# A change to a kernel

A Trainium2 kernel in raw Bass. Each change is traced through the code before it is run; then its result is given, and at the end why.

## The inputs

From the reference program:

~~~python
kernel_name = 'mk_xattn_ffn_d1_seqx_r4_da2e3f'
~~~

The reference program's inputs, by name, type and shape:

~~~text
x: float32 [4, 512, 256]
ctx_1024: float32 [4, 512, 256]
L0_xattn_Wq: float32 [256, 256]
L0_xattn_bq: float32 [256]
L0_xattn_Wk: float32 [256, 256]
L0_xattn_bk: float32 [256]
L0_xattn_Wv: float32 [256, 256]
L0_xattn_bv: float32 [256]
L0_xattn_Wg: float32 [256, 256]
L0_xattn_bg: float32 [256]
L0_xattn_Wo: float32 [256, 256]
L0_xattn_bo: float32 [256]
L0_ffn_gate_w: float32 [256, 8]
L0_ffn_base_wgu: float32 [256, 1408]
L0_ffn_base_wd: float32 [704, 256]
L0_ffn_exp_wgu: float32 [8, 256, 1408]
L0_ffn_exp_wd: float32 [8, 704, 256]
~~~

## The kernel

This version passes the check below. Parts that the changes do not touch are left out, as marked.

~~~python
from contextlib import ExitStack
import concourse.bass as bass
from concourse import mybir
F32 = mybir.dt.float32
F32R = mybir.dt.float32r
I32 = mybir.dt.int32
ALU = mybir.AluOpType
ACT = mybir.ActivationFunctionType
X = mybir.AxisListType.X
ds = bass.ds
P = 128
BATCH, NTOK, D = 4, 512, 256
T = BATCH * NTOK
KD = D // P
HEADS, HDIM = 16, 16
GH = HEADS // 2
SEG = 256
NSEG = T // SEG
UNITS = NSEG + BATCH
PAIRS = GH // 2
LN_EPS = 1e-5
F = 704
FB = 6
FSZ = [P] * (F // P) + [F % P]
E = 8
TOPK = 2
JOBS = T * TOPK // SEG + E - 1
COLS = 2 * (JOBS + 1)
ROWS = T + SEG
BIG = 3.0e38
def build(nc, x, ctx_in, Wq, bq, Wk, bk, Wv, bv, Wg, bg, Wo, bo, gate_w, base_wgu, base_wd,
# ... lines 32 to 35 left out
    out_seg = out[0:T, :].rearrange("(s p a) d -> s p (a d)", p=P, a=2)
    xn_seg = xn_tab[0:T, :].rearrange("(s p a) d -> s p (a d)", p=P, a=2)
    es = ExitStack()
    with es:
        def sb(name, shape, dt=F32, where=None):
            return (where or es).enter_context(nc.sbuf_tensor(name, shape, dt))
        def ps(name, shape=(P, 512), where=None):
            return (where or es).enter_context(nc.psum_tensor(name, list(shape), F32))
        starts = []
        def sem(name, start=0):
            made = es.enter_context(nc.semaphore(name))
            starts.append((made, start))
            return made
        def at(waited, count):
            return count + next(n for made, n in starts if made is waited)
        x_all = sb("x_all", [P, NSEG, 2 * D])
        ident = sb("ident", [P, P])
        headmask = sb("headmask", [P, GH])
# ... lines 54 to 59 stand in the diff
        wg_s = sb("wg_s", [P, KD, D])
        wo_s = sb("wo_s", [P, KD, D])
        gw_s = sb("gw_s", [P, KD, E])
        bias_s = sb("bias_s", [P, 3, 2])
# ... lines 64 to 66 left out
        gT = sb("gT", [P, UNITS * SEG])
        attn = sb("attn", [P, UNITS * SEG])
# ... lines 69 to 71 left out
        veps = [sb(f"veps{h}", [P, 2]) for h in range(2)]
        rstd = [sb(f"rstd{h}", [P, 2]) for h in range(2)]
        raw_gu0 = sb("raw_gu0", [P, KD, 2 * F])
        raw_d0 = sb("raw_d0", [P, FB, D])
        logits = sb("logits", [P, 2 * NSEG, E])
# ... lines 77 to 80 left out
        qT = sb("qT", [P, UNITS * SEG], where=early)
        kT = sb("kT", [P, UNITS * SEG], where=early)
        v_all = sb("v_all", [P, UNITS * 2, P], where=early)
        km = [sb(f"km{r}", [P, 2, SEG], where=early) for r in range(PAIRS)]
        qs = [sb(f"qs{h}", [P, SEG], where=early) for h in range(2)]
        vpad = [sb(f"vpad{h}", [P, 2, GH, P], where=early) for h in range(2)]
# ... lines 87 to 89 left out
        rsum = [sb(f"rsum{h}", [P, 2, GH], where=early) for h in range(2)]
        rinv = [sb(f"rinv{h}", [P, 2, GH], where=early) for h in range(2)]
        rexp = [sb(f"rexp{h}", [P, 2, GH, HDIM], where=early) for h in range(2)]
# ... lines 93 to 96 left out
        shared = ExitStack()
        x2h = sb("x2h", [P, NSEG, KD, SEG], F32R, where=shared)
        x2l = sb("x2l", [P, NSEG, KD, SEG], F32R, where=shared)
        shared.close()
# ... lines 101 to 117 left out
        NT = 2 * NSEG
        desc = sb("desc", [P, E])
        k256 = sb("k256", [P, T // SEG])
        jcol = sb("jcol", [1, JOBS + 1])
        rowid = sb("rowid", [P, TOPK, NT])
        spare = sb("spare", [P, JOBS + 1, 2])
        iota = sb("iota", [P, P])
        m1 = sb("m1", [P, TOPK, NT])
        eq = sb("eq", [P, NT, E])
        fi = sb("fi", [P, NT])
        sel = sb("sel", [P, TOPK, NT, E])
        l2 = sb("l2", [P, NT, E])
        wexp = sb("wexp", [P, 3, NT])
        wts = sb("wts", [P, TOPK, NT])
        member = sb("member", [P, NT, E])
        scan = [sb(f"scan{r}", [P, NT, E]) for r in range(2)]
        ntile = sb("ntile", [P, E, T // SEG])
        tiles = sb("tiles", [P, E])
        tend = [sb(f"tend{r}", [P, E]) for r in range(2)]
        pos = sb("pos", [P, NT, E])
        poss = sb("poss", [P, TOPK, NT])
        posi = sb("posi", [P, 3, TOPK, NT], I32)
        posf = sb("posf", [P, 2, TOPK, NT])
        jobe = sb("jobe", [1, JOBS + 1, E])
        jobf = sb("jobf", [1, JOBS + 1])
        jobi = sb("jobi", [1, JOBS + 1], I32)
# ... lines 144 to 149 left out
        zero = sb("zero", [P, 2, D])
        bank = [ps(f"bank{n}") for n in range(8)]
        ld_w = sem("ld_w")
# ... lines 153 to 156 left out
        consts = sem("consts")
        dv = sem("dv")
        gp = sem("gp")
        var_rdy = sem("var_rdy")
        rstd_rdy = sem("rstd_rdy")
        xn_rdy = sem("xn_rdy")
        xt_ps = sem("xt_ps", 2)
        ct_ps = sem("ct_ps", 2)
        xt_ev = sem("xt_ev", 1)
# ... lines 166 to 171 stand in the diff
        s_ps = sem("s_ps", 9)
        m_rdy = sem("m_rdy")
        p_rdy = sem("p_rdy", 4)
        t_ps = sem("t_ps", 3)
# ... lines 176 to 178 left out
        rt_ps = sem("rt_ps", 2)
# ... lines 180 to 184 left out
        x1_rdy = sem("x1_rdy", 2)
# ... lines 186 to 190 left out
        x2h_rdy, x2l_rdy = sem("x2h_rdy", 2), sem("x2l_rdy", 2)
        ld_gu = [sem(f"ld_gu{h}") for h in range(2)]
        ld_d = [sem(f"ld_d{h}") for h in range(2)]
        wh_rdy, wl_rdy = sem("wh_rdy"), sem("wl_rdy")
# ... lines 195 to 213 left out
        def alone(eng):
            eng.sem_inc(passed, 1)
        def view(t, *shape):
            pat = {2: "p (a b) -> p a b", 3: "p (a b c) -> p a b c"}[len(shape)]
            n = 1
            for k in shape:
                n *= k
# ... lines 221 to 226 stand in the diff
        @block.sync
        def _(sp):
            def load_ctx(s, h):
                sp.dma_start(ctx_s[h][:, :], ctx_seg[s]).then_inc(ld_c[h], 16)
# ... lines 231 to 236 stand in the diff
                    sp.sem_inc(made, start)
            with sp.Fori(1, NSEG // 2) as i:
                for h in range(2):
                    sp.wait_ge(ld_c[h], 16 * i)
                    alone(sp)
                    sp.wait_ge(ct_ps, at(ct_ps, 2 * i + (h - 1)))
                    load_ctx(2 * i + h, h)
            def load_gu(h, w):
                sp.dma_start(raw_gu[h][:, :, :], w.rearrange("(k p) f -> p k f", p=P)).then_inc(ld_gu[h], 16)
# ... lines 246 to 251 left out
            with sp.Fori(0, NSEG // 2) as i:
                for h in range(2):
                    sp.wait_ge(xn2_rdy, 2 * i + (h + 1))
                    alone(sp)
                    sp.wait_ge(xn2_st[h], at(xn2_st[h], 16 * i))
                    sp.dma_start(xn_seg[2 * i + h], xn[h][:, :, :].rearrange("p a d -> p (a d)")).then_inc(xn2_st[h], 16)
            sp.wait_ge(consts, 2)
            sp.dma_start(xn_tab[T:ROWS, :].rearrange("(a p) d -> p a d", a=2), zero[:, :, :]).then_inc(zero_st, 16)
            sp.dma_start(out[T:ROWS, :].rearrange("(a p) d -> p a d", a=2), zero[:, :, :]).then_inc(zero_st, 16)
            def expert_of(j):
                return ds(sp.value_load(jobi[0:1, ds(j, 1)], min_val=0, max_val=E - 1), 1)
            def expert_gu(j, h):
                sp.wait_ge(wl_rdy, FB * j)
                alone(sp)
                load_gu(h, exp_wgu[expert_of(j), :, :].rearrange("u k f -> (u k) f"))
            def expert_d(j, h):
                sp.wait_ge(wdl_rdy, FB * j)
                alone(sp)
                load_d(h, exp_wd[expert_of(j), :, :].rearrange("u k n -> (u k) n"))
            def store(s, h, n):
                sp.wait_ge(y_rdy, at(y_rdy, s + 1))
                alone(sp)
# ... lines 274 to 278 left out
            sp.wait_ge(wl_rdy, FB)
# ... lines 280 to 282 left out
            with sp.Fori(1, NSEG // 2 - 1) as i:
# ... lines 284 to 291 left out
            with sp.Fori(1, JOBS // 2) as i:
# ... lines 293 to 296 left out
            expert_d(JOBS - 1, 0)
            for h, n in enumerate((JOBS // 2 + 1, JOBS // 2)):
                sp.wait_ge(ld_gu[h], raw_loads(h, n))
# ... lines 300 to 303 left out
            for a in range(2):
                sp.wait_ge(scat[a], at(scat[a], 16 * JOBS))
            sp.wait_ge(zero_st, 32)
        @block.gpsimd
        def _(pool):
            n = [0]
            def step(ins):
                n[0] += 1
                ins.then_inc(gp, 1)
                pool.wait_ge(gp, n[0])
            step(pool.memset(ident[:, :], 0.0))
            step(pool.affine_select(out=ident[:, :], in_=ident[:, :], compare_op=ALU.not_equal, fill=1.0,
                                    base=0, pattern=[[-1, P]], channel_multiplier=1))
            step(pool.memset(headmask[:, :], 1.0))
            step(pool.affine_select(out=headmask[:, :], in_=headmask[:, :], compare_op=ALU.is_ge, fill=0.0,
                                    base=0, pattern=[[-HDIM, GH]], channel_multiplier=1))
# ... lines 320 to 325 stand in the diff
                                    base=0, pattern=[[1, P]], channel_multiplier=-1))
# ... lines 327 to 373 stand in the diff
            def token_low2(s, h):
                pool.wait_ge(x2h_rdy, at(x2h_rdy, s + 1))
                alone(pool)
# ... lines 377 to 397 stand in the diff
                pool.wait_ge(xn2_st[h], at(xn2_st[h], 16 * (NSEG // 2)))
            def gather(j, h):
                pool.wait_ge(tj_ps, at(tj_ps, j))
                alone(pool)
                pool.tensor_copy(slot_g[:, :], toki[:, ds(2 * j, 2)]).then_inc(sg_cp, 1)
                pool.wait_ge(sg_cp, j + 1)
                alone(pool)
                for a in range(2):
                    pool.indirect_dma_start(xg[h][:, a, :], None, xn_tab[:, :],
                                            bass.IndirectOffsetOnAxis(slot_g[:, a:a + 1], 0)).then_inc(gath[h][a], 16)
            def scatter(j, h, first=False):
                if not first:
                    for a in range(2):
                        pool.wait_ge(scat[a], 16 * j)
                    alone(pool)
                pool.tensor_copy(slot_s[:, :], toki[:, ds(2 * j, 2)]).then_inc(ss_cp, 1)
                pool.wait_ge(ss_cp, at(ss_cp, j + 1))
                pool.wait_ge(y_rdy, at(y_rdy, j + (NSEG + 1)))
                alone(pool)
                for a in range(2):
                    pool.indirect_dma_start(out[:, :], bass.IndirectOffsetOnAxis(slot_s[:, a:a + 1], 0),
                                            y_s[h][:, a, :], None, compute_op=ALU.add).then_inc(scat[a], 16)
            def expert_job(j, h, n, last=False, previous="job"):
                if not last:
# ... lines 422 to 425 left out
                if previous:
                    scatter(j - 1, 1 - h, first=previous == "first")
                if not last:
# ... lines 429 to 431 left out
            expert_job(0, 0, 1, previous=None)
            for h in range(2):
                pool.wait_ge(out_st[h], at(out_st[h], 16 * (NSEG // 2)))
            expert_job(1, 1, 1, previous="first")
            expert_job(2, 0, 2)
            with pool.Fori(1, JOBS // 2 - 1) as i:
                expert_job(2 * i + 1, 1, i + 1)
                expert_job(2 * i + 2, 0, i + 2)
            expert_job(JOBS - 2, 1, JOBS // 2)
            expert_job(JOBS - 1, 0, JOBS // 2 + 1, last=True)
            scatter(JOBS - 1, 0)
        @block.scalar
        def _(sc):
            loads = [(w_s[:, :, :], w.rearrange("(k p) o -> p k o", p=P)) for w_s, w in
                     ((wq_s, Wq), (wk_s, Wk), (wg_s, Wg), (wv_s, Wv), (wo_s, Wo), (gw_s, gate_w))]
            for n, b in enumerate((bq, bk, bg)):
                for ob in range(2):
                    loads.append((bias_s[:, n, ob:ob + 1], b[ob * P:(ob + 1) * P].rearrange("(p u) -> p u", u=1)))
# ... lines 450 to 456 stand in the diff
            def input_tile(s, h):
                sc.wait_ge(xt_ps, at(xt_ps, s + 1))
                sc.wait_ge(v_ps, at(v_ps, s - 1))
                sc.activation(xT[h][:, :, :], view(bank[0], KD, SEG), ACT.Copy).then_inc(xt_ev, 1)
            def projected(s):
                g0, g1 = ds(SEG * s, SEG), ds(T + P * s, P)
                sc.wait_ge(q_ps, s + 1)
                sc.activation(qT[:, g0], bank[2][:, 0:SEG], ACT.Identity, bias=bias_m[:, 0, 0:1], scale=0.25)
                sc.activation(qT[:, g1], bank[2][:, SEG:SEG + P], ACT.Identity, bias=bias_m[:, 0, 1:2],
                              scale=0.25).then_inc(q_ev, 1)
                sc.wait_ge(g_ps1, s + 1)
                sc.activation(gT[:, g0], bank[4][:, 0:SEG], ACT.Exp, bias=bias_m[:, 1, 0:1], scale=-1.0)
                sc.activation(gT[:, g1], bank[4][:, SEG:SEG + P], ACT.Exp, bias=bias_m[:, 1, 1:2],
                              scale=-1.0).then_inc(ge_ev, 1)
            input_tile(0, 0)
            with sc.Fori(0, NSEG // 2 - 1) as i:
# ... lines 473 to 478 left out
            def exps(g, h, hp):
                r = g % 2 if isinstance(g, int) else hp % 2
                sc.wait_ge(t_ps, at(t_ps, 2 * g - 2))
                for qb in range(2):
                    sc.wait_ge(m_rdy, 2 * g + (qb + 1))
                    for k in range(2):
                        last = sc.activation(prob[r][:, qb, k, :], view(bank[2 * r + qb], 2, SEG)[:, k, :],
                                             ACT.Exp, bias=nmax[r][:, qb, k:k + 1],
                                             accum_out=rsum[h][:, qb, 2 * hp + k:2 * hp + k + 1])
                    last.then_inc(p_rdy, 1)
            def evacuate(g, hp):
                r = hp % 2
# ... lines 491 to 493 left out
            def attend(i, last_units=False):
                for c in range(2 * PAIRS):
# ... lines 496 to 500 left out
                    if c % PAIRS == PAIRS - 1:
                        h = c // PAIRS
                        sc.wait_ge(rt_ps, at(rt_ps, 2 * i + (h + 1)))
# ... lines 504 to 514 left out
            def attention_tile(s, h):
                sc.wait_ge(xo_ps, at(xo_ps, s - 1))
                sc.activation(ag[h][:, 0:SEG], attn[:, ds(SEG * s, SEG)], ACT.Copy)
                sc.activation(ag[h][:, SEG:SEG + P], attn[:, ds(P * s + T, P)], ACT.Copy).then_inc(ag_rdy, 1)
            def tokens2(s, h):
# ... lines 520 to 523 left out
                sc.activation(x2h[:, ds(s, 1), :, :].rearrange("p u k t -> p (u k) t"),
                              view(bank[2 + h], KD, SEG), ACT.Copy).then_inc(x2h_rdy, 1)
            sc.wait_ge(gated, UNITS)
# ... lines 527 to 553 left out
            def weigh(j, h):
                sc.wait_ge(dn_ps, at(dn_ps, FB * j + FB * (NSEG + 1)))
                sc.wait_ge(ss_cp, at(ss_cp, j))
                for a in range(2):
                    ins = sc.activation(y_s[h][:, a, :], view(bank[4 + h], 2, D)[:, a, :], ACT.Copy,
                                        scale=tokf[:, 1, ds(2 * j + a, 1)])
                ins.then_inc(y_rdy, 1)
            def mlp(m, j=None, h=None, n=None, n_next=1, own=True, following=True, previous=True):
                for fb in range(FB):
                    silu(m, fb)
                    if fb:
                        act_high(m, fb - 1)
                    if j is None:
                        continue
                    if fb < 3 and own:
                        split_down(j, h, fb + 3)
                    if fb == 2 and previous:
                        weigh(j - 1, 1 - h)
                    if fb >= 3 and following:
                        if fb == 3:
                            sc.wait_ge(ld_d[1 - h], raw_loads(1 - h, n_next, 32))
                        split_down(j + 1, 1 - h, fb - 3)
                        if fb == 4:
                            token_high(j + 1, 1 - h)
                act_high(m, FB - 1)
            for s in range(2):
                mlp(s)
# ... lines 581 to 583 left out
            with sc.Fori(2, NSEG - 1) as s:
                mlp(s)
            mlp(NSEG - 1, -1, 1, own=False, previous=False)
            mlp(NSEG, 0, 0, n_next=1, previous=False)
            for h in range(2):
                sc.wait_ge(out_st[h], at(out_st[h], 16 * (NSEG // 2)))
            with sc.Fori(0, JOBS // 2 - 1) as i:
                mlp(2 * i + (NSEG + 1), 2 * i + 1, 1, n_next=i + 2)
                mlp(2 * i + (NSEG + 2), 2 * i + 2, 0, n_next=i + 2)
            mlp(NSEG + JOBS - 2, JOBS - 2, 1, n_next=JOBS // 2 + 1)
            mlp(NSEG + JOBS - 1, JOBS - 1, 0, following=False)
            weigh(JOBS - 1, 0)
# ... lines 596 to 602 stand in the diff
                        last = pe.transpose(dst[:, kd * SEG + a * P:kd * SEG + (a + 1) * P],
                                            src[:, a, kd * P:(kd + 1) * P], ident[:, :])
                return last
            def input_tiles(s, h, n):
# ... lines 607 to 612 left out
            def project(s, bk, w, src, done, free):
                pe.wait_ge(free, at(free, s))
                for n, (c0, t0) in enumerate(((0, 0), (SEG, P))):
                    for kd in range(KD):
                        last = pe.matmul(bank[bk][:, c0:c0 + SEG - t0], w[:, kd, n * P:(n + 1) * P],
                                         src[:, kd, t0:SEG], start=(kd == 0), stop=(kd == KD - 1))
                last.then_inc(done, 1)
            def projections(s, h):
                pe.wait_ge(xt_ev, at(xt_ev, s + 1))
                project(s, 2, wq_s, xT[h], q_ps, q_ev)
                project(s, 4, wg_s, xT[h], g_ps1, ge_ev)
                pe.wait_ge(ct_ev, at(ct_ev, s + 1))
                project(s, 3, wk_s, cT[h], k_ps, k_ev)
                pe.wait_ge(v_ev, at(v_ev, s))
                for a in range(2):
                    n = P if a == 0 else D
                    for kd in range(KD):
                        last = pe.matmul(bank[5][:, a * D:a * D + n], cT[h][:, kd, a * P:(a + 1) * P],
                                         wv_s[:, kd, 0:n], start=(kd == 0), stop=(kd == KD - 1))
                last.then_inc(v_ps, 1)
            input_tiles(0, 0, 1)
            with pe.Fori(0, NSEG // 2 - 1) as i:
# ... lines 635 to 640 left out
            def scores(g, u, h, hp):
                if hp == 0:
                    pe.wait_ge(qs_rdy, u + 1)
                pe.wait_ge(km_rdy, g + 1)
                for qb in range(2):
                    pe.wait_ge(p_rdy, at(p_rdy, 2 * g + (qb - 3)))
                    pe.matmul(bank[2 * (hp % 2) + qb][:, :], qs[h][:, qb * P:(qb + 1) * P],
                              km[hp][:, :, :].rearrange("p k t -> p (k t)"), start=True, stop=True).then_inc(s_ps, 1)
            def transpose_probs(g, hp):
                pe.wait_ge(p_rdy, at(p_rdy, 2 * g + 2))
                for k in range(2):
                    pe.wait_ge(pt_ev[k], at(pt_ev[k], g))
                    for kb in range(2):
                        for qb in range(2):
                            last = pe.transpose(bank[4 + k][:, kb * SEG + qb * P:kb * SEG + (qb + 1) * P],
                                                prob[hp % 2][:, qb, k, kb * P:(kb + 1) * P], ident[:, :])
                    last.then_inc(t_ps, 1)
            def values(g, u, h, hp):
                if hp == 0:
                    pe.wait_ge(vp_rdy, u + 1)
                    pe.wait_ge(o_ev, at(o_ev, u))
                for k in range(2):
                    pe.wait_ge(pt_ev[k], at(pt_ev[k], g + 1))
                    for kb in range(2):
                        last = pe.matmul(bank[6][:, 0:SEG], vpad[h][:, kb, 2 * hp + k, :], pT[hp % 2][k][:, kb, :],
                                         start=(hp == 0 and k == 0 and kb == 0),
                                         stop=(hp == PAIRS - 1 and k == 1 and kb == 1))
                last.then_inc(pv_ps, 1)
                if hp == PAIRS - 1:
                    pe.wait_ge(rexp_rdy, u + 1)
                    pe.wait_ge(rts_rdy, at(rts_rdy, u))
                    for qb in range(2):
                        last = pe.transpose(bank[7][:, qb * P:(qb + 1) * P],
                                            rexp[h][:, qb, :, :].rearrange("p g c -> p (g c)"), ident[:, :])
                    last.then_inc(rt_ps, 1)
            def attend(i, last_units=False):
                for c in range(2 * PAIRS):
                    g = 8 * i + c
                    if not (last_units and c + 2 >= 2 * PAIRS):
                        n = c + 2
                        scores(g + 2, 2 * i + n // PAIRS, (n // PAIRS) % 2, n % PAIRS)
# ... lines 682 to 687 stand in the diff
            with pe.Fori(0, UNITS // 2 - 1) as i:
                attend(i)
            attend(UNITS // 2 - 1, True)
            def out_project(s, h):
                pe.wait_ge(ag_rdy, s + 1)
                pe.wait_ge(x1_rdy, at(x1_rdy, s - 1))
                xo = view(bank[h], 2, D)
                even, odd, group1 = (ag[h][:, c * P:(c + 1) * P] for c in range(3))
                pe.matmul(xo[:, 0, :], even, wo_s[:, 0, :], start=True, stop=True)
# ... lines 697 to 707 stand in the diff
                    for kd in range(KD):
                        last = pe.matmul(bank[7][:, ds(2 * E * s + a * E, E)], x2T[h][:, kd, a * P:(a + 1) * P],
                                         gw_s[:, kd, :], start=(kd == 0), stop=(kd == KD - 1))
                last.then_inc(lg_ps, 1)
            for h in range(2):
                out_project(h, h)
            with pe.Fori(0, NSEG // 2 - 1) as i:
                for h in range(2):
                    router_logits(2 * i + h, h)
            for h in range(2):
                router_logits(NSEG - 2 + h, h, next_one=False)
            def up(m, fb, high, low):
                sz = FSZ[fb]
                for n, (t, free, done) in enumerate(((0, sg_rdy, g_ps), (1, a_rdy, u_ps))):
                    pe.wait_ge(free, at(free, FB * m + (fb - 1)))
                    alone(pe)
                    o = bank[2 * n + fb % 2][0:sz, 0:SEG]
                    f0 = t * F + fb * P
                    for kd in range(KD):
                        pe.matmul(o, wh_gu[:, kd, f0:f0 + sz], high(kd), start=(kd == 0), stop=False)
                        pe.matmul(o, wh_gu[:, kd, f0:f0 + sz], low(kd), start=False, stop=False)
                        last = pe.matmul(o, wl_gu[:, kd, f0:f0 + sz], high(kd), start=False, stop=(kd == KD - 1))
                    last.then_inc(done, 1)
            def down(m, fb, h):
# ... lines 732 to 737 left out
                for a in range(2):
# ... lines 739 to 743 left out
                    last = pe.matmul(y[:, a, :], act_l[0:sz, fb, t], wh_d[0:sz, fb, :], start=False,
                                     stop=(fb == FB - 1 and a == 1), skip_group_check=True)
                last.then_inc(dn_ps, 1)
            def mlp(m, h, high, low, previous=True, each=None, job=None):
                for fb in range(FB):
                    if job is not None:
                        pe.wait_ge(wl_rdy, FB * job + (FB + fb + 1))
                    up(m, fb, high, low)
                    if fb >= 2:
                        if job is not None:
                            pe.wait_ge(wdl_rdy, FB * job + (FB + fb - 1))
                        down(m, fb - 2, h)
                    elif previous:
                        if job is not None and previous != "shared":
                            pe.wait_ge(wdl_rdy, FB * job + (fb + 5))
# ... lines 759 to 769 stand in the diff
                    mem = member[:, :, :].rearrange("p t e -> p (t e)")
                    pe.matmul(bank[7][:, 0:P], tri[:, :], mem, start=True, stop=True)
                    pe.matmul(bank[7][:, P:2 * P], ones[:, :], mem, start=True, stop=True).then_inc(pre_ps, 1)
            slots = bank[7][:, 0:2 * COLS]
            def place_tokens(s):
                def each(fb):
# ... lines 776 to 779 left out
                return each
# ... lines 781 to 785 left out
            def expert_job(j, h, n_next=None, previous=True):
                def each(fb):
                    if fb == 3 and n_next is not None:
# ... lines 789 to 797 stand in the diff
                      skip_group_check=True).then_inc(hot_ps, 1)
            with pe.Fori(1, 3) as i:
                for h in range(2):
                    shared(2 * i + h, h, each=place_tokens(2 * i + h))
            shared(NSEG - 2, 0)
            shared(NSEG - 1, 1, each=lambda fb: job_tokens(0, 0, 1) if fb == 3 else None)
            expert_job(0, 0, 1, previous="shared")
            with pe.Fori(0, JOBS // 2 - 1) as i:
                expert_job(2 * i + 1, 1, i + 2)
                expert_job(2 * i + 2, 0, i + 2)
            expert_job(JOBS - 2, 1, JOBS // 2 + 1)
            expert_job(JOBS - 1, 0)
            for fb in (FB - 2, FB - 1):
                pe.wait_ge(wdl_rdy, FB * JOBS + (fb + 1))
                down(NSEG + JOBS - 1, fb, 0)
        @block.vector
        def _(ve):
# ... lines 815 to 820 left out
            def step(ins):
                mark(ins)
                chained()
            def loop_of(i, per):
                chain.update(i=i, per=per, at=chain["n"])
            def loop_end(count):
                assert chain["n"] - chain["at"] == chain["per"], (chain, "per")
                chain["n"] += chain["per"] * (count - 1)
                chain.update(i=0, per=0)
            def variance(src, h, done):
                alone(ve)
# ... lines 832 to 834 left out
                alone(ve)
# ... lines 836 to 838 left out
                ve.tensor_scalar(veps[h][:, :], mv[h][:, :, 1], LN_EPS, None, ALU.add).then_inc(done, 1)
            def normalise(src, h, done):
                for a in range(2):
                    last = ve.tensor_scalar(xn[h][:, a, :], src[:, a, :], mv[h][:, a, 0:1], rstd[h][:, a:a + 1],
                                            ALU.subtract, ALU.mult)
                last.then_inc(done, 1)
            def seg_rows(s):
                return x_all[:, ds(s, 1), :].rearrange("p u (a d) -> p (u a) d", a=2)
# ... lines 847 to 850 left out
            def norm(s, h):
                ve.wait_ge(rstd_rdy, s + 1)
                ve.wait_ge(xt_ps, at(xt_ps, s - 1))
                normalise(seg_rows(s), h, xn_rdy)
            def keys(s):
                ve.wait_ge(k_ps, s + 1)
# ... lines 857 to 871 stand in the diff
                ve.tensor_tensor(v_all[:, ds(2 * s, 2), :], pv[:, :, 0:P],
                                 bv_b[:, 0:P].unsqueeze(1).to_broadcast([P, 2, P]), ALU.add)
                ve.tensor_tensor(v_all[:, ds(2 * NSEG + s, 1), :].rearrange("p u f -> p (u f)"), pv[:, 1, P:D],
                                 bv_b[:, P:D], ALU.add).then_inc(v_ev, 1)
            def project_steps(s, h, ahead=2):
                if ahead >= 1:
# ... lines 878 to 887 stand in the diff
                variance(seg_rows(h), h, var_rdy)
            for h in range(2):
                norm(h, h)
            context_tile(0, 0)
            ve.wait_ge(ld_x2, 16)
            with ve.Fori(0, NSEG // 2 - 1) as i:
# ... lines 894 to 899 left out
            def maxima(g, hp):
                for qb in range(2):
                    ve.wait_ge(s_ps, at(s_ps, 2 * g + (qb + 1)))
                    ve.tensor_reduce(nmax[hp % 2][:, qb, :], view(bank[2 * (hp % 2) + qb], 2, SEG), X, ALU.max,
                                     negate=True).then_inc(m_rdy, 1)
            def evacuate(g, hp):
                ve.wait_ge(t_ps, at(t_ps, 2 * g + 1))
                ve.wait_ge(pv_ps, at(pv_ps, g - 1))
                ve.tensor_copy(pT[hp % 2][0][:, :, :], view(bank[4], 2, SEG)).then_inc(pt_ev[0], 1)
            def attend(i, last_units=False):
                for c in range(2 * PAIRS):
                    g = 8 * i + c
                    h = c // PAIRS
                    u = 2 * i + h
                    if not (last_units and c + 2 >= 2 * PAIRS):
                        maxima(g + 2, (c + 2) % PAIRS)
                    if not (last_units and c + 1 >= 2 * PAIRS):
                        evacuate(g + 1, (c + 1) % PAIRS)
                    if c % PAIRS == PAIRS - 2:
                        ve.wait_ge(p_rdy, at(p_rdy, 2 * g + 4))
                        step(ve.reciprocal(rinv[h][:, :, :], rsum[h][:, :, :]))
                        ve.tensor_copy(rexp[h][:, :, :, :], rinv[h][:, :, :].unsqueeze(3).to_broadcast([P, 2, GH, HDIM]))\
                            .then_inc(rexp_rdy, 1)
                    if c % PAIRS == PAIRS - 1:
                        ve.wait_ge(rts_rdy, at(rts_rdy, u + 1))
                        ve.tensor_tensor(attn[:, ds(SEG * u, SEG)], bank[6][:, 0:SEG], rts[h][:, :],
                                         ALU.mult).then_inc(o_ev, 1)
# ... lines 927 to 932 stand in the diff
            with ve.Fori(0, UNITS // 2 - 1) as i:
                loop_of(i, 2)
                attend(i)
            loop_end(UNITS // 2 - 1)
            attend(UNITS // 2 - 1, True)
            def high_up(m, r, fb):
                ve.tensor_copy(gu(wh_gu, fb), gu(raw_gu[r], fb)).then_inc(wh_rdy, 1)
            def low_up(m, r, fb):
# ... lines 941 to 951 stand in the diff
                ve.tensor_tensor(seg_rows(s), seg_rows(s), view(bank[h], 2, D), ALU.add).then_inc(x1_rdy, 1)
                ve.wait_ge(x1_rdy, at(x1_rdy, s + 1))
                variance(seg_rows(s), h, var2)
# ... lines 955 to 961 left out
            with ve.Fori(0, NSEG // 2 - 1) as i:
                loop_of(i, 8)
                for h in range(2):
                    residual1(2 * i + (h + 1), 1 - h)
                    norm2(2 * i + h, h, i)
            loop_end(NSEG // 2 - 1)
# ... lines 968 to 973 stand in the diff
            def top(c, src):
                step(ve.tensor_reduce(m1[:, c, :], src, X, ALU.max))
                step(ve.tensor_tensor(eq[:, :, :], src, over_e(m1[:, c, :]), ALU.is_equal))
                step(ve.tensor_tensor(eq[:, :, :], eq[:, :, :], by_e, ALU.mult))
                step(ve.tensor_reduce(fi[:, :], eq[:, :, :], X, ALU.max))
                step(ve.tensor_tensor(sel[:, c, :, :], by_e, over_e(fi[:, :]), ALU.is_equal))
            def route_top():
                ve.wait_ge(lg_ps, at(lg_ps, NSEG))
                step(ve.tensor_copy(logits[:, :, :], view(bank[7], 2 * NSEG, E)))
                ve.wait_ge(consts, 2)
                top(0, logits[:, :, :])
            def route_second():
                step(ve.scalar_tensor_tensor(out=l2[:, :, :], in0=sel[:, 0, :, :], scalar=-BIG, in1=logits[:, :, :],
                                             op0=ALU.mult, op1=ALU.add))
                top(1, l2[:, :, :])
                ve.tensor_tensor(wexp[:, 0, :], m1[:, 1, :], m1[:, 0, :], ALU.subtract).then_inc(dif_rdy, 1)
                ve.tensor_tensor(member[:, :, :], sel[:, 0, :, :], sel[:, 1, :, :], ALU.add).then_inc(m_in, 1)
            def route_weights():
                ve.wait_ge(ex_rdy, 1)
                step(ve.tensor_scalar(wexp[:, 2, :], wexp[:, 1, :], 1.0, None, ALU.add))
                step(ve.reciprocal(wts[:, 0, :], wexp[:, 2, :]))
                step(ve.tensor_tensor(wts[:, 1, :], wts[:, 0, :], wexp[:, 1, :], ALU.mult))
            def route_counts():
                ve.wait_ge(pre_ps, 1)
                step(ve.tensor_copy(scan[0][:, :, :], view(bank[7], 2, NT, E)[:, 1, :, :]))
                step(ve.tensor_copy(pos[:, :, :], view(bank[7], 2, NT, E)[:, 0, :, :]))
                step(ve.tensor_tensor(pos[:, :, :], pos[:, :, :], scan[0][:, :, :], ALU.subtract))
                r, d = 0, 1
                while d < NT:
                    step(ve.tensor_copy(scan[1 - r][:, 0:d, :], scan[r][:, 0:d, :]))
                    step(ve.tensor_tensor(scan[1 - r][:, d:NT, :], scan[r][:, d:NT, :], scan[r][:, 0:NT - d, :], ALU.add))
                    r, d = 1 - r, 2 * d
                step(ve.tensor_tensor(pos[:, :, :], pos[:, :, :], scan[r][:, :, :], ALU.add))
            def route_jobs():
                step(ve.tensor_tensor(ntile[:, :, :], scan[(NT.bit_length() - 1) % 2][:, NT - 1, :].unsqueeze(2).to_broadcast([P, E, T // SEG]),
                                      k256[:, :].unsqueeze(1).to_broadcast([P, E, T // SEG]), ALU.is_gt))
                step(ve.tensor_reduce(tiles[:, :], ntile[:, :, :], X, ALU.add))
                step(ve.tensor_copy(tend[0][:, :], tiles[:, :]))
                r, d = 0, 1
                while d < E:
# ... lines 1014 to 1021 left out
            def route_places():
# ... lines 1023 to 1035 left out
                ve.sem_inc(pre_ev, 1)
# ... lines 1037 to 1039 left out
            def one_hot(s, c):
# ... lines 1041 to 1045 left out
                ve.tensor_scalar(val[c % 4][:, 1, :], iota[:, 0:COLS], col_of[:, k], wt_of[:, k],
                                 ALU.is_equal, ALU.mult).then_inc(hot_rdy, 1)
            def gate(m, fb):
# ... lines 1049 to 1053 left out
                ve.tensor_tensor(act[fb % 2][0:sz, :], sg[fb % 2][0:sz, :], bank[2 + fb % 2][0:sz, 0:SEG],
                                 ALU.mult).then_inc(a_rdy, 1)
# ... lines 1056 to 1069 left out
            def residual(s, h, n):
                ve.wait_ge(dn_ps, at(dn_ps, FB * s + FB))
                ve.wait_ge(out_st[h], at(out_st[h], 16 * n - 16))
                ve.tensor_tensor(y_s[h][:, :, :], seg_rows(s), view(bank[4 + h], 2, D), ALU.add).then_inc(y_rdy, 1)
# ... lines 1074 to 1077 left out
            def mlp(m, each=lambda fb: None, job=None, h=None, n_next=None):
                for fb in range(FB):
                    gate(m, fb)
                    if fb:
                        act_low(m, fb - 1)
                    if n_next is not None:
                        if fb == 0:
                            ve.wait_ge(ld_gu[1 - h], raw_loads(1 - h, n_next))
                        high_up(job + 2, 1 - h, fb)
                        if fb:
                            low_up(job + 2, 1 - h, fb - 1)
                        if fb == 4:
                            token_low(job + 1, 1 - h)
                    each(fb)
                act_low(m, FB - 1)
                if n_next is not None:
                    low_up(job + 2, 1 - h, FB - 1)
            def hot_and_residual(s, h, n):
                def each(fb):
# ... lines 1097 to 1132 left out
~~~

## The check

Each version is built for the chip and then run in the instruction-level simulator with its race detector on. The run must end, and the outputs must be finite and agree with the reference within bounds. A version can fail by a data race, a semaphore race, a deadlock, NaN or inf, wrong values, a read of memory that it has not written, or a refusal by the build. The simulator fills memory that was never written with NaN and refuses most reads of bytes that still belong to an earlier tile.

## Change 1, to the kernel above

~~~diff
--- before.py
+++ after.py
@@ -54,6 +54,7 @@
         ones = sb("ones", [P, P])
         tri = sb("tri", [P, P])
         halves = sb("halves", [P, 2])
+        minus1 = sb("minus1", [P, 1])
         wq_s = sb("wq_s", [P, KD, D])
         wk_s = sb("wk_s", [P, KD, D])
         wv_s = sb("wv_s", [P, KD, D])
@@ -166,6 +167,7 @@
         ct_ev = sem("ct_ev", 1)
         q_ps, k_ps, g_ps1, v_ps = sem("q_ps"), sem("k_ps"), sem("g_ps1"), sem("v_ps", 2)
         q_ev, k_ev, ge_ev, v_ev = sem("q_ev", 1), sem("k_ev", 1), sem("ge_ev", 1), sem("v_ev", 1)
+        gate_sum = sem("gate_sum")
         gate_rdy = sem("gate_rdy")
         bm_rdy = sem("bm_rdy")
         qs_rdy, vp_rdy, km_rdy = sem("qs_rdy"), sem("vp_rdy"), sem("km_rdy")
@@ -221,6 +223,7 @@
             return t[:, 0:n].rearrange(pat, **dict(zip("abc", shape)))
         def gu(t, fb):
             return t[:, :, :].rearrange("p k (t f) -> p k t f", t=2)[:, :, :, fb * P:fb * P + FSZ[fb]]
+        WEIGHT_LOADS = 14
         HOT = 8
         def raw_loads(h, n, size=16):
             return size * n + (size if h == 0 else 0)
@@ -231,6 +234,7 @@
             for h in range(2):
                 sp.dma_start(x_all[:, h, :], x_seg[h]).then_inc(ld_x[h], 16)
                 load_ctx(h, h)
+            sp.wait_ge(ld_w, 16 * WEIGHT_LOADS)
             sp.dma_start(x_all[:, 2:NSEG, :], x_seg[2:NSEG].rearrange("s p d -> p s d")).then_inc(ld_x2, 16)
             for made, start in starts:
                 if start:
@@ -320,6 +324,7 @@
             step(pool.affine_select(out=headmask[:, :], in_=headmask[:, :], compare_op=ALU.is_ge, fill=0.0,
                                     base=HDIM - 1, pattern=[[HDIM, GH]], channel_multiplier=-1))
             step(pool.memset(halves[:, :], -0.5))
+            step(pool.memset(minus1[:, :], -1.0))
             step(pool.memset(ones[:, :], 1.0))
             step(pool.memset(tri[:, :], 1.0))
             step(pool.affine_select(out=tri[:, :], in_=tri[:, :], compare_op=ALU.is_gt, fill=0.0,
@@ -327,47 +332,62 @@
             for h in range(2):
                 step(pool.memset(vpad[h][:, :, :, :], 0.0))
             pool.sem_inc(consts, 1)
-            with pool.Fori(0, NSEG // 2) as i:
-                for h in range(2):
-                    pool.wait_ge(var_rdy, 2 * i + (h + 1))
-                    pool.tensor_tensor(rstd[h][:, :], veps[h][:, :], halves[:, :], ALU.pow).then_inc(rstd_rdy, 1)
+            def rsqrt1(s, h):
+                pool.wait_ge(var_rdy, s + 1)
+                pool.tensor_tensor(rstd[h][:, :], veps[h][:, :], halves[:, :], ALU.pow).then_inc(rstd_rdy, 1)
+            def gate_of(s):
+                pool.wait_ge(ge_ev, at(ge_ev, s + 1))
+                alone(pool)
+                g0, g1 = gT[:, ds(SEG * s, SEG)], gT[:, ds(T + P * s, P)]
+                pool.tensor_scalar(g0, g0, 1.0, None, ALU.add)
+                pool.tensor_scalar(g1, g1, 1.0, None, ALU.add).then_inc(gate_sum, 1)
+                pool.wait_ge(gate_sum, s + 1)
+                alone(pool)
+                pool.tensor_tensor(g0, g0, minus1[:, 0:1].to_broadcast([P, SEG]), ALU.pow)
+                pool.tensor_tensor(g1, g1, minus1[:, 0:1].to_broadcast([P, P]), ALU.pow).then_inc(gate_rdy, 1)
+            def operands(u, h):
+                cols = ds(SEG * u, SEG)
+                pool.wait_ge(s_ps, at(s_ps, 8 * u - 8))
+                alone(pool)
+                pool.tensor_copy(qs[h][:, :], qT[:, cols]).then_inc(qs_rdy, 1)
+                for hp in range(PAIRS):
+                    pool.wait_ge(s_ps, at(s_ps, 8 * u + (2 * hp - 6)))
+                    alone(pool)
+                    pool.tensor_tensor(km[hp][:, :, :],
+                                       kT[:, cols].unsqueeze(1).to_broadcast([P, 2, SEG]),
+                                       headmask[:, 2 * hp:2 * hp + 2].unsqueeze(2).to_broadcast([P, 2, SEG]),
+                                       ALU.mult).then_inc(km_rdy, 1)
+                pool.wait_ge(rt_ps, at(rt_ps, u - 1))
+                alone(pool)
+                for kb in range(2):
+                    diag = vpad[h][:, kb, :, :].rearrange("p g c -> p (g c)")
+                    last = pool.tensor_copy(
+                        bass.AP(diag.tensor, diag.offset, [list(diag.ap[0]), [P + HDIM, GH], [1, HDIM]]),
+                        v_all[:, ds(2 * u + kb, 1), :].rearrange("p u (g c) -> p (u g) c", g=GH))
+                last.then_inc(vp_rdy, 1)
+            for h in range(2):
+                rsqrt1(h, h)
+            with pool.Fori(0, NSEG // 2 - 1) as i:
+                for h in range(2):
+                    rsqrt1(2 * i + (h + 2), h)
+                    gate_of(2 * i + h)
+            pool.wait_ge(q_ev, at(q_ev, 1))
+            pool.wait_ge(k_ev, at(k_ev, 1))
+            pool.wait_ge(v_ev, at(v_ev, 1))
+            operands(0, 0)
+            for h in range(2):
+                gate_of(NSEG - 2 + h)
             pool.wait_ge(q_ev, at(q_ev, NSEG))
             pool.wait_ge(k_ev, at(k_ev, NSEG))
             pool.wait_ge(v_ev, at(v_ev, NSEG))
-            with pool.Fori(0, UNITS // 2) as i:
-                for h in range(2):
-                    u = 2 * i + h
-                    cols = ds(SEG * u, SEG)
-                    pool.wait_ge(s_ps, at(s_ps, 8 * u - 8))
-                    alone(pool)
-                    pool.tensor_copy(qs[h][:, :], qT[:, cols]).then_inc(qs_rdy, 1)
-                    for hp in range(PAIRS):
-                        pool.wait_ge(s_ps, at(s_ps, 8 * u + (2 * hp - 6)))
-                        alone(pool)
-                        pool.tensor_tensor(km[hp][:, :, :],
-                                           kT[:, cols].unsqueeze(1).to_broadcast([P, 2, SEG]),
-                                           headmask[:, 2 * hp:2 * hp + 2].unsqueeze(2).to_broadcast([P, 2, SEG]),
-                                           ALU.mult).then_inc(km_rdy, 1)
-                    pool.wait_ge(rt_ps, at(rt_ps, u - 1))
-                    alone(pool)
-                    for kb in range(2):
-                        diag = vpad[h][:, kb, :, :].rearrange("p g c -> p (g c)")
-                        last = pool.tensor_copy(
-                            bass.AP(diag.tensor, diag.offset, [list(diag.ap[0]), [P + HDIM, GH], [1, HDIM]]),
-                            v_all[:, ds(2 * u + kb, 1), :].rearrange("p u (g c) -> p (u g) c", g=GH))
-                    last.then_inc(vp_rdy, 1)
+            operands(1, 1)
+            with pool.Fori(1, UNITS // 2) as i:
+                for h in range(2):
+                    operands(2 * i + h, h)
             pool.tensor_tensor(x_all[:, :, :].rearrange("p s (a d) -> p (s a) d", a=2),
                                x_all[:, :, :].rearrange("p s (a d) -> p (s a) d", a=2),
                                bo_b[:, :].unsqueeze(1).to_broadcast([P, 2 * NSEG, D]), ALU.add).then_inc(xbo_rdy, 1)
             pool.wait_ge(o_ev, at(o_ev, UNITS))
-            step(pool.memset(zero[:, :, :], 0.0))
-            step(pool.iota(desc[:, :], [[-1, E]], base=E, channel_multiplier=0, allow_small_or_imprecise_dtypes=True))
-            step(pool.iota(k256[:, :], [[SEG, T // SEG]], base=0, channel_multiplier=0, allow_small_or_imprecise_dtypes=True))
-            step(pool.iota(jcol[:, :], [[1, JOBS + 1]], base=0, channel_multiplier=0, allow_small_or_imprecise_dtypes=True))
-            step(pool.iota(rowid[:, :, :].rearrange("p c (s a) -> p c s a", a=2), [[0, TOPK], [SEG, NSEG], [1, 2]], base=1, channel_multiplier=2, allow_small_or_imprecise_dtypes=True))
-            step(pool.iota(spare[:, :, :], [[0, JOBS + 1], [P, 2]], base=T + 1, channel_multiplier=1, allow_small_or_imprecise_dtypes=True))
-            step(pool.iota(iota[:, :], [[1, P]], base=0, channel_multiplier=0, allow_small_or_imprecise_dtypes=True))
-            pool.sem_inc(consts, 1)
             def rsqrt2(s, h):
                 pool.wait_ge(var2, s + 1)
                 pool.tensor_tensor(rstd[h][:, :], veps[h][:, :], halves[:, :], ALU.pow).then_inc(rstd2, 1)
@@ -377,21 +397,29 @@
                 pool.tensor_tensor(x2l[:, ds(s, 1), :, :].rearrange("p u k t -> p (u k) t"), x2T[h][:, :, :],
                                    x2h[:, ds(s, 1), :, :].rearrange("p u k t -> p (u k) t").bitcast(F32),
                                    ALU.subtract).then_inc(x2l_rdy, 1)
-            for h in range(2):
-                rsqrt2(h, h)
-            with pool.Fori(0, NSEG // 2 - 1) as i:
-                for h in range(2):
-                    token_low2(2 * i + h, h)
-                    rsqrt2(2 * i + (h + 2), h)
-            for h in range(2):
-                token_low2(NSEG - 2 + h, h)
             def low_down(m, r, blocks=range(FB)):
                 for fb in blocks:
                     sz = FSZ[fb]
                     pool.wait_ge(wd_rdy, FB * m + (fb + 1))
                     pool.tensor_tensor(wl_d[0:sz, fb, :], raw_d[r][0:sz, fb, :],
                                        wh_d[0:sz, fb, :].bitcast(F32), ALU.subtract).then_inc(wdl_rdy, 1)
+            for h in range(2):
+                rsqrt2(h, h)
             low_down(0, 0)
+            with pool.Fori(0, NSEG // 2 - 1) as i:
+                for h in range(2):
+                    token_low2(2 * i + h, h)
+                    rsqrt2(2 * i + (h + 2), h)
+            for h in range(2):
+                token_low2(NSEG - 2 + h, h)
+            step(pool.memset(zero[:, :, :], 0.0))
+            step(pool.iota(desc[:, :], [[-1, E]], base=E, channel_multiplier=0, allow_small_or_imprecise_dtypes=True))
+            step(pool.iota(k256[:, :], [[SEG, T // SEG]], base=0, channel_multiplier=0, allow_small_or_imprecise_dtypes=True))
+            step(pool.iota(jcol[:, :], [[1, JOBS + 1]], base=0, channel_multiplier=0, allow_small_or_imprecise_dtypes=True))
+            step(pool.iota(rowid[:, :, :].rearrange("p c (s a) -> p c s a", a=2), [[0, TOPK], [SEG, NSEG], [1, 2]], base=1, channel_multiplier=2, allow_small_or_imprecise_dtypes=True))
+            step(pool.iota(spare[:, :, :], [[0, JOBS + 1], [P, 2]], base=T + 1, channel_multiplier=1, allow_small_or_imprecise_dtypes=True))
+            step(pool.iota(iota[:, :], [[1, P]], base=0, channel_multiplier=0, allow_small_or_imprecise_dtypes=True))
+            pool.sem_inc(consts, 1)
             pool.wait_ge(slots_rdy, 1)
             pool.wait_ge(zero_st, 32)
             for h in range(2):
@@ -450,7 +478,8 @@
             loads += [(bv_b[:, :], bv.partition_broadcast(P)), (bo_b[:, :], bo.partition_broadcast(P))]
             for dst, src in loads:
                 sc.dma_start(dst, src).then_inc(ld_w, 16)
-            sc.wait_ge(ld_w, 16 * len(loads))
+            assert len(loads) == WEIGHT_LOADS
+            sc.wait_ge(ld_w, 16 * WEIGHT_LOADS)
             sc.activation(bias_m[:, 0, :], bias_s[:, 0, :], ACT.Copy, scale=0.25)
             sc.activation(bias_m[:, 1, :], bias_s[:, 2, :], ACT.Copy, scale=-1.0).then_inc(bm_rdy, 1)
             sc.wait_ge(bm_rdy, 1)
@@ -596,7 +625,7 @@
         @block.tensor
         def _(pe):
             pe.wait_ge(consts, 1)
-            pe.wait_ge(ld_w, 16 * 14)
+            pe.wait_ge(ld_w, 16 * WEIGHT_LOADS)
             def transposes(dst, src):
                 for kd in range(KD):
                     for a in range(2):
@@ -682,6 +711,8 @@
                     if not (last_units and c + 1 >= 2 * PAIRS):
                         transpose_probs(g + 1, (c + 1) % PAIRS)
                     values(g, 2 * i + c // PAIRS, c // PAIRS, c % PAIRS)
+            for evacuated in (q_ev, k_ev, v_ev, ge_ev):
+                pe.wait_ge(evacuated, at(evacuated, NSEG))
             scores(0, 0, 0, 0)
             scores(1, 0, 0, 1)
             transpose_probs(0, 0)
@@ -697,11 +728,11 @@
                 pe.matmul(xo[:, 1, :], odd, wo_s[:, 0, :], start=True, stop=False)
                 pe.matmul(xo[:, 1, :], group1, wo_s[:, 1, :], start=False, stop=True).then_inc(xo_ps, 1)
             def router_logits(s, h, next_one=True):
+                if next_one:
+                    out_project(s + 2, h)
                 pe.wait_ge(xn2_rdy, s + 1)
                 pe.wait_ge(x2h_rdy, at(x2h_rdy, s - 1))
                 transposes(bank[2 + h], xn[h]).then_inc(t2_ps, 1)
-                if next_one:
-                    out_project(s + 2, h)
                 pe.wait_ge(t2_ev, s + 1)
                 alone(pe)
                 for a in range(2):
@@ -759,11 +790,11 @@
                         down(m - 1, fb + FB - 2, 1 - h)
                     if each:
                         each(fb)
-            def shared(s, h, previous=True, each=None):
+            def shared(s, h, previous=True, each=None, job=None):
                 def tokens(t):
                     return lambda kd: t[:, ds(s, 1), kd, :].rearrange("p u t -> p (u t)")
                 pe.wait_ge(x2l_rdy, at(x2l_rdy, s + 1))
-                mlp(s, h, tokens(x2h), tokens(x2l), previous, each)
+                mlp(s, h, tokens(x2h), tokens(x2l), previous, each, job)
             def count_tokens(fb):
                 if fb == 0:
                     pe.wait_ge(m_in, 1)
@@ -789,9 +820,10 @@
                         job_tokens(j + 1, 1 - h, n_next)
                 pe.wait_ge(xjl_rdy, at(xjl_rdy, j + 1))
                 mlp(j + NSEG, h, lambda kd: xjh[h][:, kd, :], lambda kd: xjl[h][:, kd, :], previous, each, j)
-            pe.wait_ge(wl_rdy, FB)
+            pe.wait_ge(x1_rdy, at(x1_rdy, NSEG))
+            pe.wait_ge(x2h_rdy, at(x2h_rdy, NSEG))
+            shared(0, 0, previous=False, job=-1)
             pe.wait_ge(wdl_rdy, FB)
-            shared(0, 0, previous=False)
             shared(1, 1, each=count_tokens)
             pe.wait_ge(pre_ev, 1)
             pe.matmul(slots, ones[:, :], val[0][:, :, :].rearrange("p v c -> p (v c)"), start=True, stop=False,
@@ -857,15 +889,6 @@
                 ve.tensor_scalar(kT[:, ds(SEG * s, SEG)], bank[3][:, 0:SEG], bias_s[:, 1, 0:1], None, ALU.add)
                 ve.tensor_scalar(kT[:, ds(T + P * s, P)], bank[3][:, SEG:SEG + P], bias_s[:, 1, 1:2], None,
                                  ALU.add).then_inc(k_ev, 1)
-            def gate_of(s):
-                g0, g1 = ds(SEG * s, SEG), ds(T + P * s, P)
-                ve.wait_ge(ge_ev, at(ge_ev, s + 1))
-                ve.tensor_scalar(gT[:, g0], gT[:, g0], 1.0, None, ALU.add)
-                ve.tensor_scalar(gT[:, g1], gT[:, g1], 1.0, None, ALU.add).then_inc(gate_rdy, 1)
-                ve.wait_ge(gate_rdy, s + 1)
-                alone(ve)
-                ve.reciprocal(gT[:, g0], gT[:, g0])
-                ve.reciprocal(gT[:, g1], gT[:, g1])
             def values_of(s):
                 ve.wait_ge(v_ps, at(v_ps, s + 1))
                 pv = view(bank[5], 2, D)
@@ -878,10 +901,9 @@
                     context_tile(s + 1, 1 - h)
                 if ahead >= 2:
                     variance(seg_rows(s + 2), h, var_rdy)
-                gate_of(s)
+                keys(s)
                 if ahead >= 2:
                     norm(s + 2, h)
-                keys(s)
                 values_of(s)
             for h in range(2):
                 ve.wait_ge(ld_x[h], 16)
@@ -927,6 +949,7 @@
                         ve.wait_ge(o_ev, at(o_ev, u + 1))
                         ve.tensor_tensor(attn[:, ds(SEG * u, SEG)], attn[:, ds(SEG * u, SEG)], gT[:, ds(SEG * u, SEG)],
                                          ALU.mult).then_inc(gated, 1)
+            ve.wait_ge(gate_rdy, NSEG)
             maxima(0, 0)
             maxima(1, 1)
             evacuate(0, 0)
@@ -941,11 +964,6 @@
                 ve.wait_ge(wh_rdy, FB * m + (fb + 1))
                 ve.tensor_tensor(gu(wl_gu, fb), gu(raw_gu[r], fb), gu(wh_gu, fb).bitcast(F32),
                                  ALU.subtract).then_inc(wl_rdy, 1)
-            ve.wait_ge(ld_gu[0], 16)
-            for fb in range(FB):
-                high_up(0, 0, fb)
-            for fb in range(FB):
-                low_up(0, 0, fb)
             ve.wait_ge(o_ev, at(o_ev, UNITS))
             def residual1(s, h):
                 ve.wait_ge(xo_ps, at(xo_ps, s + 1))
@@ -968,6 +986,12 @@
             residual1(NSEG - 1, 1)
             norm2(NSEG - 2, 0, NSEG // 2 - 1)
             norm2(NSEG - 1, 1, NSEG // 2 - 1)
+            ve.wait_ge(ld_gu[0], 16)
+            for fb in range(FB):
+                high_up(0, 0, fb)
+                if fb:
+                    low_up(0, 0, fb - 1)
+            low_up(0, 0, FB - 1)
             by_e = desc[:, :].unsqueeze(1).to_broadcast([P, NT, E])
             def over_e(t):
                 return t.unsqueeze(2).to_broadcast([P, NT, E])
~~~

### Trace

1. The hunks in order.
- SBUF gains `minus1` [P,1]; semaphores gain `gate_sum`, with start 0. `WEIGHT_LOADS = 14` is new.
- SP waits `ld_w` before the `x_all[:, 2:NSEG]` load and before the start increments.
- Pool gets one more memset. `gate_of` (columns of `gT`) moves from Vector to Pool. `operands(0,0)` runs before the last two gates. The iota block moves behind `token_low2`, and `low_down(0,0)` moves in front of it.
- Scalar and PE use the named constant 14.
- PE adds waits on `q_ev, k_ev, v_ev, ge_ev` before `scores(0,...)`. `out_project(s+2)` moves ahead of the transposes of s. `shared` takes `job`, and the first call has `job=-1` plus waits on `x1_rdy` and `x2h_rdy`.
- Vector loses `gate_of`, does `keys` before `norm`, waits `gate_rdy` before attention, and prepares the shared MLP's up-weights after `norm2`.

2. Load count. Six weights, 3*2 biases and two broadcasts give 14, so the assertion holds and the target is 224. Scalar issues these loads from its opening lines, which wait on nothing printed. SP blocking there delays the start values, but the loads need none of them. No cycle forms.

3. Pool gate operands. `gT[:, ds(256*s,256)]` is fp32 SBUF. `minus1[:, 0:1].to_broadcast([P, SEG])` is an SBUF source with step 0, and `pow` on Pool is already used by `rsqrt1`. PSUM is not touched, which the PSUM page forbids to GpSimd. `minus1` is written by a stepped memset with a wait on `gp`. For s=7, g1 is 2048+896 to 3072, the end of `UNITS*SEG` = 3072.

4. Does the in-place `pow` read unfinished sums? Both adds precede `gate_sum`, and the wait is `gate_sum >= s+1`. The GPSIMD page of the Trainium skill names only reads of another core's partitions as the hazard. The data here never changes partitions. The Vector reader waits `gate_rdy, NSEG` = 8, and eight calls (six in the loop for s=0..5, then 6 and 7) each give one increment.

5. Can the projection phase jam? Pool order is rsqrt 0, 1, 2, gate 0, rsqrt 3, gate 1, and so on.
- Vector at s=1 does variance(3), keys(1), then norm(3), which needs `rstd_rdy >= 4`. Pool needs gate 0, hence `ge_ev >= 2`: PE's gate projection of 0 and Scalar's evacuation. Of the xn tiles those need only 0 and 1.
- In the middle, norm(6) at s=4 needs gate 3, whose projection waits on `ge_ev` of 2. Before it, PE needs k and v evacuations of tile 1 for tile 2, and Vector finished them at s=1.
- keys(s) now precedes norm(s+2). It needs `k_ps >= s+1`, thus ct_ev of s, and context s was issued one step earlier. The old code already waited for the gate projection of s at this place. What PE does in 635-640 is not shown, but its k projection follows the gate projection directly in `projections`.

6. Is `q_ev >= 2` ambiguous for Pool? PE waits `q_ev >= 1` before projecting tile 0, and Scalar cannot increment until that projection is done. So SP's start comes first, and the second increment is tile 0's. The same holds for `k_ev` and `v_ev`. Unit 0 reads qT and kT columns 0..255 and v_all blocks 0,1, all from tile 0.

7. Early operands. `operands(0,0)` waits s_ps at 1, then 3, 5, 7, 9, all met by the start of 9; rt_ps at 1 is met by 2. `operands(1,1)` waits s_ps 11 for hp=0, which is scores(0) done. PE reaches scores(0) once the evacuations are done, and Vector reaches maxima once gate 7 is done; both gates precede `operands(1,1)` on Pool. The `Fori(1,6)` covers units 2..11.

8. PSUM at the attention start. Pool used to hold unit 0 until all evacuations were done, which protected banks 2 to 5. That protection is gone, but the added PE loop waits `q_ev`, `k_ev`, `v_ev`, `ge_ev` at 9 each. Banks 2, 3, 4 and 5 are therefore drained before `scores` and `transpose_probs`. A collision is closed there.

9. x_all. The Pool add of `bo_b` still follows `v_ev` 9, which Vector increments after all its norms. Its order against statistics is kept.

10. Router order. `out_project(s+2,h)` for s=0 waits `ag_rdy >= 3` and `x1_rdy >= 3`, so residual1(0). Vector's residual1(0) needs out_project(0) and no later PE work, so this side moves. For s=5 it waits x1_rdy 8, residual1(5), and out_project(5) was issued at router 3. On Scalar, attention_tile(2) waits xo_ps for tile 0 only. But would Scalar put tokens2(0) before it? tokens2(0) needs t2_ps from the transposes that PE now issues after this wait, so that order would lock. The call order stands in lines 527-553, left out. Nothing printed shows the bad order.

11. Pool `low_down(0,0)` waits `wd_rdy` 1..6 before `token_low2(0)`. If Scalar split the down weights only after all tokens2, Pool would hold rsqrt2(2) and jam. That order also lies in the omitted lines; the printed code leaves it open. Memory is fine, since Pool stands past `o_ev` of all units.

12. Iota block. `consts` 2 now comes after the token work. SP waits for it after its xn2 store loop, and Vector only in `route_top` after all norm2. None of token_low2's printed waits need it. The `step` count holds no loop.

13. Vector weights. `low_up(0,0,fb-1)` waits `wh_rdy >= fb`, produced just before; the last waits 6. SP's later `wl_rdy, FB` wait is still met, and nothing printed before norm2 waits on it.

14. PE first shared MLP. With job=-1 the waits are wl_rdy `-6+6+fb+1` = 1..6. wdl_rdy is fb-1 for fb>=2, which is 1 for block 0 and 4 for block 3. Blocks 4 and 5 run inside `shared(1,1)`, behind `wdl_rdy, FB`. `previous=False` skips the other branch.

15. Banks 0 to 3 at that point. x1_rdy at 10 means all eight residuals have read banks 0 and 1. x2h_rdy at 10 means all eight token copies have read 2 and 3. Both targets equal the total increments plus start 2.

16. Vector chain. The removed `gate_of` held no `step`, so the `per` assertions are untouched. `sem_inc(consts)` remains twice.

17. Weighing. The riskiest new access is PE's early write into banks 2 to 5 after Pool's gate was loosened, closed by `pe.wait_ge(evacuated, at(evacuated, NSEG))`. The remaining danger is a deadlock through Scalar's unseen order (steps 10 and 11). The natural order, attention tile two ahead and down weights first, would let both moves run. No fault follows from the printed lines, so a pass is expected, with a hang as the alternative.

Verdict before the run: it passes the check (chance of passing: 75 in 100).

### Result

The version passed the check.

## Why change 1 passed

A near version failed with a data race:

~~~text
PsumBankConflict: PSUM bank conflict (core 0): PE WRITE(bank3) and the earlier Activation READ(bank3) both use PSUM bank 3, partitions 0-31, and nothing orders them: the earlier instruction is Activation instruction #346 and engine PE is only synchronized with Activation instructions through #345.
Prior Instruction I-1641 : ACT Activation out=[dt.float32r@x2h_set+3584:[[4096, 128], [1, 512]]] in=[dt.float32@bank3_set:[[512, 128], [1, 512]], 0, 1, 0] func=ActivationFunctionType.Copy  update:S[x2h_rdy]++1
[cut]
~~~

From that version to this one:

~~~diff
--- before.py
+++ after.py
@@ -821,4 +821,6 @@
                 pe.wait_ge(xjl_rdy, at(xjl_rdy, j + 1))
                 mlp(j + NSEG, h, lambda kd: xjh[h][:, kd, :], lambda kd: xjl[h][:, kd, :], previous, each, j)
+            pe.wait_ge(x1_rdy, at(x1_rdy, NSEG))
+            pe.wait_ge(x2h_rdy, at(x2h_rdy, NSEG))
             shared(0, 0, previous=False, job=-1)
             pe.wait_ge(wdl_rdy, FB)
~~~

The place where the near version breaks is the first shared MLP. In the old kernel PE waited `pe.wait_ge(wdl_rdy, FB)` before `shared(0, 0, previous=False)`. Pool ran `low_down(0, 0)` only after `token_low2(NSEG - 2 + h, h)`, and that waits for the last `x2h_rdy`. So the down-weight count also proved that Scalar had drained banks 2 and 3. The change moves `low_down(0, 0)` ahead of the token work and lets PE enter with `job=-1`, so that proof is gone. `shared(0, ...)` itself waits `x2l_rdy` for tile 0 only, and the `x2h_rdy` wait of the last `router_logits` reaches only the x2h copy of tile 5.

The near version lacks the two new waits. Its message names the Scalar copy to `x2h_set+3584`: 3584 = 7*512, so tile 7, read from `bank[2 + h]` = bank 3. The PE write is likely `up` with n=1, fb=1, which targets bank 3. `pe.wait_ge(x2h_rdy, at(x2h_rdy, NSEG))` waits for 10, all eight copies.

The deciding rule comes from the message: two engines on one bank and partitions need an order. The PSUM page says the same per bank and quadrant. The `x1_rdy` wait states the same for banks 0 and 1. The printed code already implies it: `mlp` with `job=-1` waits `wl_rdy` at 1 before the first `up`, and Vector now produces that count only after `residual1(NSEG - 1, 1)`. Leaving out that wait alone is not run.

On a chip. No chip run of this version is shown, and a pass in the simulator leaves that open.

The trace in hindsight. The forecast was right. Step 15 decided it: `x2h_rdy` at 10 is eight increments plus start 2, so banks 2 and 3 are drained. It did not say what made the wait necessary. PE no longer waits `wdl_rdy` before the first `up` into bank 3 (block 1, while the `wdl_rdy` waits inside `mlp` begin at block 2), and after the move of `low_down(0, 0)` that count would no longer prove the drain anyway. Step 17 ranked banks 2 to 5 at the attention start as riskiest; that place is closed as step 8 says, but the near version's fault lies at step 15's place. Steps 10 and 11 rested on Scalar's omitted call order, and step 17 on a guess at it. The pass settles both doubts for the simulator: no hang arises from `out_project` first or from the early `low_down`.

To carry over. When a producer such as `low_down` is moved earlier, or a wait on it is moved later, list what its semaphore also proved by program order, here that Scalar had drained the PSUM banks, and check that some wait of the consumer still proves that, directly or through a chain of waits.
